# A change to a kernel

A Trainium2 kernel in raw Bass. Each change is traced through the code before it is run; then its result is given, and at the end why.

## The inputs

From the reference program:

~~~python
kernel_name = 'mk_gps_d1_gnn_r8_c4d255'
~~~

The reference program's inputs, by name, type and shape:

~~~text
x: float32 [6250, 256]
src: int32 [206250]
dst: int32 [206250]
edge_attr_16: float32 [206250, 16]
edge_attr_4: float32 [206250, 4]
L0_gnn_W_n: float32 [256, 256]
L0_gnn_attn_l: float32 [8, 32, 4]
L0_gnn_attn_r: float32 [8, 32, 4]
L0_gnn_attn_m: float32 [8, 16, 4]
L0_mix_Wqkv: float32 [256, 768]
L0_mix_Wout: float32 [256, 256]
L0_mix_gamma: float32 [256]
L0_ffn_Wr: float32 [256, 8]
L0_ffn_br: float32 [8]
L0_ffn_W1: float32 [8, 256, 256]
L0_ffn_b1: float32 [8, 256]
L0_ffn_g1: float32 [8, 256]
L0_ffn_be1: float32 [8, 256]
L0_ffn_m1: float32 [8, 256]
L0_ffn_v1: float32 [8, 256]
L0_ffn_W2: float32 [8, 256, 256]
L0_ffn_b2: float32 [8, 256]
L0_ffn_g2: float32 [8, 256]
L0_ffn_be2: float32 [8, 256]
L0_ffn_m2: float32 [8, 256]
L0_ffn_v2: float32 [8, 256]
L0_ffn_Wo: float32 [8, 256, 256]
L0_ffn_bo: float32 [8, 256]
~~~

## The kernel

This version passes the check below. Parts that the changes do not touch are left out, as marked.

~~~python
from contextlib import ExitStack
from functools import partial
import concourse.bass as bass
from concourse import mybir
F32 = mybir.dt.float32
BF16 = mybir.dt.bfloat16
I32 = mybir.dt.int32
U16 = mybir.dt.uint16
F32R = mybir.dt.float32r
ALU = mybir.AluOpType
ACT = mybir.ActivationFunctionType
AX_X = mybir.AxisListType.X
RMAX = bass.bass_isa.ReduceOp.max
P = 128
N = 6250
NT = -(-N // P)
NP = NT * P
LAST = N - (NT - 1) * P
D = 256
KD = D // P
H = 8
DH = D // H
T = 4
HT = H * T
F = 16
E = 206250
C = 8
GE = C * P
G = -(-E // GE)
EP = G * GE
PAD_DST = 8191
NO_DST = 8190
V = G + NT - 1
VK = -(-V // P)
VP = VK * P
ROW = D + HT
HW = DH + 1
SUMS = H * HW + H
# ... lines 39 to 52 stand in the diff
XC = 7
BEFORE = 3
NEG = -1.0e30
SLOPE = 0.2
THIRD = 1.0 / 3.0
FIRST = 6
LEAD = 5
LN_EPS = 1e-5
BN_EPS = 1e-3
SCALE = DH ** -0.5
X = 8
EL = EP // P
class Kit:
    def __init__(self, nc, ctx):
        self.nc, self.ctx = nc, ctx
    def sb(self, name, shape, dt=F32):
        return self.ctx.enter_context(self.nc.sbuf_tensor(name, shape, dt))
    def ps(self, name, shape, dt=F32):
        return self.ctx.enter_context(self.nc.psum_tensor(name, shape, dt))
    def sem(self, name):
        return self.ctx.enter_context(self.nc.semaphore(name))
def row_of(t, n=1):
    return bass.ds(t, n)
def settle(eng):
    eng.nop(nofuse=True)
def later(t):
    return not (isinstance(t, int) and t < 2)
def tiles(eng, *stages, between=None, unrolled=False, at=(), start=None):
    def step(t, s):
        for body, lag in stages:
            if isinstance(t, int) and not 0 <= t - lag < NT:
                continue
            body(t - lag, (s + lag) % 2)
    for t in range(5):
        step(t, t % 2)
        if start and t == 0:
            start()
    if between:
        between()
    if unrolled:
        for t in range(5, NT):
            step(t, t % 2)
            if t in at:
                at[t]()
    else:
        with eng.Fori(0, (NT - 5) // 2) as k:
            for u in (0, 1):
# ... lines 100 to 116 stand in the diff
        self.ident = kit.sb("ident", [P, P])
        self.identb = kit.sb("identb", [P, P], BF16)
        self.pcol_i = kit.sb("pcol_i", [P, 1], I32)
        self.bdm = kit.sb("bdm", [C * F, C * HT])
class Carried(Constants):
    def __init__(self, nc, ctx, constants):
        kit = Kit(nc, ctx)
        self.ident, self.identb = constants.ident, constants.identb
        self.pcol_i, self.bdm = constants.pcol_i, constants.bdm
        self.vg, self.vt, self.vslot, self.vready = (
            kit.sb(n, [1, VP], I32) for n in ("vg", "vt", "vslot", "vready"))
        self.gvisit = kit.sb("gvisit", [1, G - 1], I32)
        self.tvb = kit.sb("tvb", [P, VP + 1])
        self.near = kit.sb("near", [P, NEAR * C], I32)
def phase_nodes(nc, io, scr, kept_on):
    with ExitStack() as ctx:
        kit = Kit(nc, ctx)
        sb, ps, sem = kit.sb, kit.ps, kit.sem
        with ExitStack() as early:
            starts, d_lin, dp_lin = (
                early.enter_context(nc.sbuf_tensor(n, [P, EL], I32)) for n in ("starts", "d_lin", "dp_lin"))
            d16 = early.enter_context(nc.sbuf_tensor("d16", [P, EL], U16))
            pen = early.enter_context(nc.sbuf_tensor("pen", [P, EL], BF16))
            gcol, gcol_t, gcol_n = (early.enter_context(nc.sbuf_tensor(n, [P, 2], I32)) for n in ("gcol", "gcol_t", "gcol_n"))
            gcol_b = early.enter_context(nc.sbuf_tensor("gcol_b", [P, 2], F32))
            grow_n = early.enter_context(nc.sbuf_tensor("grow_n", [1, G - 1], I32))
            vrow = early.enter_context(nc.sbuf_tensor("vrow", [P, VP], I32))
            vrow_f = early.enter_context(nc.sbuf_tensor("vrow_f", [P, VP], F32))
            passed = early.enter_context(nc.sbuf_tensor("passed", [P, 2, VP], BF16))
            ones = early.enter_context(nc.sbuf_tensor("ones", [P, P], BF16))
            quot = early.enter_context(nc.sbuf_tensor("quot", [1, VP], I32))
            tile_f = early.enter_context(nc.sbuf_tensor("tile_f", [1, VP], F32))
# ... lines 149 to 153 left out
        mixw = sb("mixw", [P, KD, D])
        qT = sb("qT", [P, 2, KD, P])
        mixo = sb("mixo", [P, 2, D])
        kexp = sb("kexp", [P, XB, D])
        mixf = kexp
        with ExitStack() as early:
            er3 = early.enter_context(nc.sbuf_tensor("er3", [P, NT, 3 * HT], BF16))
        vtile = sb("vtile", [P, NT, D + 1])
        xq = sb("xq", [P, NT, D])
        wqkv = sb("wqkv", [P, KD, 3 * D])
        wout = sb("wout", [P, KD, D])
        gamma = sb("gamma", [P, D])
        ident, identb, pcol_i, bdm = kept_on.ident, kept_on.identb, kept_on.pcol_i, kept_on.bdm
        group_i, tile_i, slot, upto, grow = kept_on.vg, kept_on.vt, kept_on.vslot, kept_on.vready, kept_on.gvisit
        eps = sb("eps", [P, 1])
        st = sb("st", [P, 2, 6])
        mv = sb("mv", [P, 2, 2])
        rstd = sb("rstd", [P, 2, 1])
        er_f = sb("er_f", [P, NT, HT])
        kmax = sb("kmax", [P, D])
        colmax = sb("colmax", [P, KD])
        ctx_sb = sb("ctx_sb", [P, KD, P])
        ctxT = sb("ctxT", [P, KD, P])
        rsum = sb("rsum", [P, KD])
        qmax = sb("qmax", [P, 2, H])
        qsum = sb("qsum", [P, 2, H])
        qrs = sb("qrs", [P, NT, H])
        pidx = sb("pidx", [P, PRE * C], I32)
        cen = sb("cen", [P, P])
# ... lines 183 to 189 stand in the diff
        ps_v = [ps(f"ps_v{i}", [P, 512]) for i in range(2)]
        ps_out = ps_v + ps_qk
        ps_row = ps_ft + [ps_qk[1], ps_v[1]]
        weights_in = sem("n_weights_in")
        late_in = sem("n_late_in")
        made = sem("n_made")
        xT_in = [sem(f"n_xT_in{i}") for i in range(2)]
        mean_ps = sem("n_mean_ps")
        centered = sem("n_centered")
        attn_wc = sem("n_attn_wc")
        x_in = [sem(f"n_x_in{i}") for i in range(XB)]
        stats = sem("n_stats")
        var_ok = sem("n_var_ok")
        std = sem("n_std")
        rstd_ok = sem("n_rstd_ok")
        turn_ps = sem("n_turn_ps")
        turn_ok = sem("n_turn_ok")
        proj = sem("n_proj")
        trow_ok = sem("n_trow_ok")
        qkv = sem("n_qkv")
        kept = sem("n_kept")
        er_step = sem("n_er_step")
        table_out = [sem(f"n_table_out{i}") for i in range(XB)]
        kmax_ok = sem("n_kmax_ok")
        kmaxT_ps = sem("n_kmaxT_ps")
        colmax_ok = sem("n_colmax_ok")
        kmaxb_ok = sem("n_kmaxb_ok")
        ksub = sem("n_ksub")
        kexp_ok = sem("n_kexp_ok")
# ... lines 219 to 238 left out
        step = sem("e_step")
# ... lines 240 to 245 left out
        UNIT, READY = 9, 11
# ... lines 247 to 252 left out
        def _(sp):
# ... lines 254 to 293 left out
            sp.dma_start(kept_on.tvb[:, 1:VP + 1], scr["visit_tile_f"].rearrange("(a n) -> a n", a=1)
                         .broadcast_to([P, VP])).then_inc(stored, 16)
# ... lines 296 to 321 left out
            for i in range(2):
                sp.wait_ge(ahead_out[i], 16 * len(range(i, PRE, 2)))
            sp.wait_ge(stored, 16 * (STORED + 3))
            for i in range(XB):
                sp.wait_ge(mix_out[i], 16 * len(range(i, NT, XB)))
        @block.gpsimd
        def _(pool):
            pool.memset(ident[:, :], 0.0).then_inc(made, 1)
            pool.memset(cen[:, :], 1.0 / D).then_inc(made, 1)
            pool.memset(eps[:, :], LN_EPS).then_inc(made, 1)
            pool.memset(vtile[:, :, D:D + 1], 1.0).then_inc(made, 1)
            pool.iota(grow_n[:, :], pattern=[[1, G - 1]], base=1, channel_multiplier=0).then_inc(made, 1)
            pool.iota(gcol_n[:, :], pattern=[[P, 2]], base=1, channel_multiplier=1).then_inc(made, 1)
            pool.iota(vrow[:, :], pattern=[[1, VP]], base=0, channel_multiplier=0).then_inc(made, 1)
            pool.memset(ones[:, :], 1.0).then_inc(made, 1)
            pool.iota(pcol_i[:, :], pattern=[[0, 1]], base=0, channel_multiplier=1).then_inc(made, 1)
            pool.wait_ge(made, UNIT)
            pool.affine_select(out=ident[:, :], in_=ident[:, :], compare_op=ALU.not_equal, fill=1.0,
                               base=0, pattern=[[-1, P]], channel_multiplier=1).then_inc(made, 1)
            pool.affine_select(out=vtile[:, NT - 1, D:D + 1], in_=vtile[:, NT - 1, D:D + 1], compare_op=ALU.is_ge,
                               fill=0.0, base=LAST - 1, pattern=[[0, 1]],
                               channel_multiplier=-1).then_inc(made, 1)
            pool.wait_ge(made, READY)
            pool.tensor_copy(identb[:, :], ident[:, :]).then_inc(made, 1)
            def store_table(t, s):
                pool.wait_ge(trow_ok, t * 2 + 1)
                if t >= XB:
                    pool.wait_ge(table_out[t % XB], 16 * (t // XB))
                pool.dma_start(scr["table"][t], trow[:, t % XR, :]).then_inc(table_out[t % XB], 16)
            tiles(pool, (store_table, 0), unrolled=True)
# ... lines 352 to 358 stand in the diff
                for c in range(C):
                    pool.indirect_dma_start(
# ... lines 361 to 367 stand in the diff
        def _(act):
            act.wait_ge(mean_ps, 1)
            for k in range(KD):
                act.copy(wcat[:, k, D:D + 2 * HT], ps_ft[k][:, 0:2 * HT]).then_inc(attn_wc, 1)
            act.wait_ge(made, UNIT)
            def spread(t, s):
                act.wait_ge(var_ok, t + 1)
                act.activation(rstd_x[:, t:t + 1], mv[:, s, 1:2], ACT.Sqrt, bias=eps[:, 0:1]).then_inc(std, 1)
            def keep_row(t, s):
                act.wait_ge(proj, t + 1)
                act.wait_ge(rstd_ok, t + 1)
                if t >= XR:
                    act.wait_ge(table_out[t % XB], 16 * ((t - XR) // XB + 1))
                act.mul(trow[:, t % XR, :], ps_row[t % 4][:, 0:ROW], rstd_x[:, t:t + 1]).then_inc(trow_ok, 1)
                act.mul(er_f[:, t, :], ps_row[t % 4][:, ROW:ROW + HT], rstd_x[:, t:t + 1]).then_inc(trow_ok, 1)
            tiles(act, (spread, 0), (keep_row, 2), unrolled=True)
            act.wait_ge(stored, 16 * STORED)
            act.wait_ge(made, READY)
            def keep(t, s):
                act.wait_ge(qkv, t + 1)
                settle(act)
                act.mul(flat(ktile, t), ps_qk[s][:, D:2 * D], rstd_x[:, row_of(t)]).then_inc(kept, 1)
                act.mul(flat(xq, t), ps_qk[s][:, 0:D], rstd_x[:, row_of(t)]).then_inc(kept, 1)
                act.mul(vtile[:, row_of(t), 0:D].rearrange("p a n -> p (a n)"), ps_v[s][:, 0:D],
                        rstd_x[:, row_of(t)]).then_inc(kept, 1)
            def exp_q(t, s):
                act.wait_ge(qsub, t + 1)
                settle(act)
                act.activation(flat(xq, t), flat(xq, t), ACT.Exp).then_inc(qexp, 1)
            tiles(act, (keep, 0), (exp_q, 1))
# ... lines 398 to 411 left out
        def _(dve):
# ... lines 413 to 433 left out
                                  ALU.subtract).then_inc(centered, 1)
            def edge_tables():
                dve.wait_ge(dst_in, 16 * 5)
                dve.wait_ge(made, UNIT)
                dve.tensor_copy(vrow_f[:, :], vrow[:, :]).then_inc(step, 1)
                dve.tensor_single_scalar(gcol_t[:, 0:1], gcol[:, 0:1], 7, ALU.arith_shift_right).then_inc(step, 1)
                dve.tensor_single_scalar(gcol_t[0:REST, 1:2], gcol[0:REST, 1:2], 7, ALU.arith_shift_right).then_inc(step, 1)
                dve.tensor_single_scalar(grow[:, :], grow[:, :], 7, ALU.arith_shift_right).then_inc(step, 1)
                dve.wait_ge(step, 4)
                for c, n in ((0, P), (1, REST)):
                    dve.tensor_tensor(gcol_b[0:n, c:c + 1], gcol_t[0:n, c:c + 1], gcol_n[0:n, c:c + 1],
                                      ALU.add).then_inc(step, 1)
                dve.tensor_tensor(grow[:, :], grow[:, :], grow_n[:, :], ALU.add).then_inc(step, 1)
                dve.wait_ge(step, 7)
                for c, n in ((0, P), (1, REST)):
                    dve.tensor_scalar(passed[0:n, c, :], vrow_f[0:n, :], gcol_b[0:n, c:c + 1], None,
                                      ALU.is_ge).then_inc(passed_ok, 1)
            def short_dst():
                dve.tensor_copy(d16[:, :], d_lin[:, :]).then_inc(derived, 1)
            def run_starts():
                dve.tensor_tensor(starts[:, :], d_lin[:, :], dp_lin[:, :], ALU.not_equal).then_inc(step, 1)
            def penalties():
                dve.wait_ge(step, 8)
                dve.tensor_scalar(pen[:, :], starts[:, :], NEG, None, ALU.mult).then_inc(derived, 1)
            def visit_rows():
                count = ps_qk[0][0:1, 0:VP]
                dve.wait_ge(counted, 1)
                dve.tensor_copy(group_i[:, :], count).then_inc(step, 1)
                dve.tensor_tensor(tile_f[:, :], vrow_f[0:1, :], count, ALU.subtract).then_inc(step, 1)
# ... lines 463 to 469 stand in the diff
                dve.tensor_scalar(quot[:, :], quot[:, :], GSLOTS, None, ALU.mult).then_inc(step, 1)
                dve.wait_ge(step, 15)
                dve.tensor_tensor(slot[:, :], group_i[:, :], quot[:, :], ALU.subtract).then_inc(visits_ok, 1)
            tiles(dve, (measure, 0), (norm, 1), unrolled=True,
                  at={14: edge_tables, 16: short_dst, 18: run_starts, 20: penalties, 27: visit_rows, 36: partial(center_qk, 0),
                      38: partial(center_qk, 1), 40: partial(center_v, 0), 42: partial(center_v, 1)}, start=center_weights)
            def heads(t):
                return xq[:, row_of(t), :].rearrange("p a (h d) -> p (a h) d", h=H)
            def maxima(t, s):
                kk = flat(ktile, t)
                dve.wait_ge(kept, t * 3 + 2)
                if isinstance(t, int) and t == 0:
                    dve.tensor_copy(kmax[:, :], kk).then_inc(kmax_ok, 1)
                else:
                    dve.wait_ge(kmax_ok, t)
                    dve.tensor_tensor(kmax[:, :], kmax[:, :], kk, ALU.max).then_inc(kmax_ok, 1)
                dve.tensor_reduce(qmax[:, s, :], heads(t), AX_X, ALU.max).then_inc(qmax_ok, 1)
                dve.wait_ge(qmax_ok, t + 1)
                dve.tensor_tensor(heads(t), heads(t), qmax[:, s, :].unsqueeze(2).broadcast_to([P, H, DH]),
                                  ALU.subtract).then_inc(qsub, 1)
            def sum_q(t, s):
                dve.wait_ge(qexp, t + 1)
                settle(dve)
                dve.tensor_reduce(qsum[:, s, :], heads(t), AX_X, ALU.add).then_inc(qsum_ok, 1)
                dve.wait_ge(qsum_ok, t + 1)
                dve.reciprocal(flat(qrs, t), qsum[:, s, :]).then_inc(qrec, 1)
            tiles(dve, (maxima, 0), (sum_q, 2))
            dve.memset(ctx_sb[:, :, :], 0.0).then_inc(ctx_c, 1)
            dve.wait_ge(trow_ok, 2 * NT)
# ... lines 499 to 509 left out
            dve.tensor_reduce(colmax[:, :], ps_tr[0][:, :, :], AX_X, ALU.max).then_inc(colmax_ok, 1)
# ... lines 511 to 520 left out
            def soften(t, s):
                dve.tensor_tensor(heads(t), heads(t), flat(qrs, t).unsqueeze(2).broadcast_to([P, H, DH]),
                                  ALU.mult).then_inc(qsm_ok, 1)
# ... lines 524 to 538 left out
            for c in range(KD):
                dve.tensor_scalar(mixw[:, c, :], ps_qk[c][:, 0:D], rsum[:, c:c + 1], SCALE,
                                  ALU.mult, ALU.mult).then_inc(mixw_ok, 1)
# ... lines 542 to 548 left out
            def finish(t, s):
                dve.wait_ge(var_ok, t + (NT + 1))
                dve.scalar_tensor_tensor(mixo[:, s, :], ps_out[t % 4][:, 0:D], mv[:, s, 0:1], gamma[:, :],
                                         ALU.subtract, ALU.mult).then_inc(ln_n, 1)
# ... lines 553 to 559 left out
                dve.scalar_tensor_tensor(mixf[:, t % XB, :], mixo[:, s, :], rstd[:, s, 0:1], ktile[:, t, :],
                                         ALU.mult, ALU.add).then_inc(mixf_ok, 1)
# ... lines 562 to 564 left out
        def _(pe):
# ... lines 566 to 572 left out
            pe.wait_ge(made, READY)
# ... lines 574 to 587 left out
            def count_visits():
                pe.wait_ge(passed_ok, 2)
                pe.matmul(ps_qk[0][:, 0:VP], ones[:, :], passed[:, 0, :], start=True, stop=False)
                pe.matmul(ps_qk[0][:, 0:VP], ones[0:REST, :], passed[0:REST, 1, :], start=False, stop=True) \
# ... lines 592 to 631 left out
                last.then_inc(ctx_mm, 1)
            pe.wait_ge(ctx_c, 1 + 2 * 4)
            for c in range(KD):
                last = pe.transpose(ps_tr[0][:, c, :], ctx_sb[:, c, :], ident[:, :])
            last.then_inc(ctxT_ps, 1)
            pe.wait_ge(ctxT_ok, 1)
            for c in range(KD):
                last = pe.matmul(ps_qk[c][:, 0:D], ctxT[:, c, :], wout[:, c, :], start=True, stop=True)
            last.then_inc(mix_mm, 1)
            pe.wait_ge(mixw_ok, KD)
            def turn_q(t, s):
                pe.wait_ge(qsm_ok, t + 1)
                if later(t):
                    pe.wait_ge(turn_ok, t - 1)
                settle(pe)
                for k in range(KD):
                    last = pe.transpose(ps_tr[s][:, k, :], part(xq, t, k), ident[:, :])
                last.then_inc(turn_ps, 1)
            def attend(t, s):
                pe.wait_ge(turn_ok, t + 1)
                if t >= 4:
                    pe.wait_ge(ln_n, t - 3)
                for k in range(KD):
                    last = pe.matmul(ps_out[t % 4][:, 0:D], qT[:, s, k, :], mixw[:, k, :],
                                     start=(k == 0), stop=(k == KD - 1))
                last.then_inc(out_mm, 1)
            tiles(pe, (turn_q, 0), (attend, 1), unrolled=True)
def phase_edges(nc, io, scr, kept_on):
    with ExitStack() as ctx:
        kit = Kit(nc, ctx)
# ... lines 662 to 668 stand in the diff
        pcol = sb("pcol", [P, 1])
        idx = sb("idx", [P, (G - NEAR) * C], I32)
        edge = sb("edge", [P, SLOTS, 2, EDGE])
        dme = sb("dme", [P, SLOTS, 2, C])
        d16r = sb("d16r", [P, SLOTS, 2, GE], U16)
        penr = sb("penr", [2 * H, SLOTS, GE + 1], BF16)
        er3 = sb("er3e", [P, SLOTS, 2, 3 * HT], BF16)
        gat = sb("gat", [P, GSLOTS, C, ROW])
        ohT = sb("ohT", [P, 2, 2, GE], BF16)
        oh = sb("oh", [P, SLOTS, 2, C, P])
        zm = sb("zm", [P, 2 * C * HT])
        lg = sb("lg", [P, 2 * C * H])
        e = sb("e", [P, C * 2 * H])
        runm = sb("runm", [2 * H, GE])
        dlt = sb("dlt", [P, 2, C * 2 * H])
        msg = sb("msg", [P, 4, C, SUMS])
        acc = sb("acc", [P, 4, SUMS])
        absn = sb("absn", [P, 2, H])
        gmax = sb("gmax", [P, 2, H])
# ... lines 688 to 694 stand in the diff
        ps_p = ps_m[:, 4 * C * H:6 * C * H]
        ps_o = ps("ps_o", [P, C, P], BF16)
        ps_s2 = ps("ps_s2", [P, 2, 512])
        ps_s = [ps_s2[:, i, :] for i in range(2)]
        idx_in = sem("g_idx_in")
        setup = sem("g_setup")
        in_ = [sem(f"g_in{i}") for i in range(SLOTS)]
        gathered = [sem(f"g_gathered{i}") for i in range(GSLOTS)]
        ready = sem("g_ready")
        ohT_ok = sem("g_ohT_ok")
        oh_ps = sem("g_oh_ps")
        oh_ok = sem("g_oh_ok")
        z_mm = sem("g_z_mm")
        zm_ok = sem("g_zm_ok")
        ends_ok = sem("g_ends_ok")
        lg_ok = sem("g_lg_ok")
        e_ok = sem("g_e_ok")
        eT_ps = sem("g_eT_ps")
        runf_ok = sem("g_runf_ok")
        runm_ok = sem("g_runm_ok")
        m_ps = sem("g_m_ps")
        dlt_ok = sem("g_dlt_ok")
        mend_ok = sem("g_mend_ok")
        p_ok = sem("g_p_ok")
        msg_ok = sem("g_msg_ok")
        sums = sem("g_sums")
        small = sem("g_small")
        max_ok = sem("g_max_ok")
        dd_ok = sem("g_dd_ok")
        sc_ok = sem("g_sc_ok")
        tmp_ok = sem("g_tmp_ok")
# ... lines 726 to 732 stand in the diff
            return isinstance(k, int) and k < low
        def pairs(eng, step, after):
            for k in range(LEAD):
                step(k, k % SLOTS)
            with eng.Fori(0, (K - LEAD) // SLOTS - 1) as i:
                for u in range(SLOTS):
                    step(i * SLOTS + (LEAD + u), (LEAD + u) % SLOTS)
            for k in range(K - SLOTS, K + after):
                step(k, k % SLOTS)
        assert (K - LEAD) % SLOTS == 0
        def loaded(k, s):
            return (k - s) * (4 * LOADS) + 16 * LOADS
        @block.sync
        def _(sp):
            def of_visit(table, v, most):
                return sp.value_load(table[0:1, row_of(v)], min_val=0, max_val=most)
            def load(g, t, s, j):
                sp.dma_start(edge[:, s, j, :], io["edge"][row_of(g), :, :].rearrange("a p c -> (a p) c")).then_inc(in_[s], 16)
                sp.dma_start(d16r[:, s, j, :], scr["dst16"].rearrange("(g n) -> g n", n=GE)[row_of(g), :]
                             .broadcast_to([P, GE])).then_inc(in_[s], 16)
                sp.dma_start(penr[H * j:H * j + H, s, :], scr["pen"][row_of(g * GE, GE + 1)].rearrange("(a n) -> a n", a=1)
                             .broadcast_to([H, GE + 1])).then_inc(in_[s], 16)
                sp.dma_start(er3[:, s, j, :], scr["er"][:, row_of(t), :].rearrange("p a c -> p (a c)")).then_inc(in_[s], 16)
            def loads(k, s):
                at = [(of_visit(vg, k * 2 + j, G - 1), of_visit(vt, k * 2 + j, NT - 1)) for j in range(2)]
                if not (isinstance(k, int) and k < SLOTS):
                    sp.wait_ge(mend_ok, k - (SLOTS - 1))
                    sp.wait_ge(z_mm, k - (SLOTS - 1))
                    settle(sp)
                for j in range(2):
                    load(*at[j], s, j)
            def store(w, q, j):
                t = of_visit(vt, w * 2 + j, NT - 1)
                sp.wait_ge(acc_ok, w * 2 + (j + 1))
                settle(sp)
                if j == 1:
                    sp.wait_ge(acc_out[2 * q], (w - q) * 8 + 16)
                elif not known(w, 1):
                    sp.wait_ge(acc_out[2 * (1 - q) + 1], w * 8 + q * 8)
                settle(sp)
                sp.dma_start(scr["acc"][row_of(t), :, :].rearrange("a p c -> (a p) c"),
                             acc[:, 2 * q + j, :]).then_inc(acc_out[2 * q + j], 16)
            for k in range(SLOTS):
                loads(k, k)
                if k == 0:
                    sp.dma_start(idx[:, :], io["src"][:, NEAR * C:]).then_inc(idx_in, 16)
            def step(k, s):
                if not known(k, 3):
                    store(k - 3, (s + 1) % 2, 1)
                if not (isinstance(k, int) and k + SLOTS >= K):
                    loads(k + SLOTS, s)
                if not (known(k, 2) or isinstance(k, int) and k >= K + 2):
                    store(k - 2, s % 2, 0)
            pairs(sp, step, 3)
            for i in range(4):
# ... lines 788 to 794 stand in the diff
                pool.indirect_dma_start(
# ... lines 796 to 802 stand in the diff
                settle(pool)
            def load_ahead(g):
                s = g % GSLOTS
                pool.dma_start(gat[:, s, :, :].rearrange("p c n -> p (c n)"),
                               scr["ahead"][AHEAD.index(g)]).then_inc(gathered[s], 16)
            def landed(g):
                parts = sum(1 if f in AHEAD else C for f in range(g % GSLOTS, g + 1, GSLOTS))
                pool.wait_ge(gathered[g % GSLOTS], 16 * parts)
                pool.nop(nofuse=True).then_inc(ready, 1)
            told = 0
            for g in range(G):
                if g == NEAR:
                    pool.wait_ge(idx_in, 16)
                if g in AHEAD and g > 1:
                    continue
                slot_free(g)
                if g in AHEAD:
                    load_ahead(g)
                else:
                    for c in range(C):
                        gather(g, c)
                        if c == C // 2 - 1:
                            while told < g:
                                landed(told)
                                told += 1
                            if g + 1 in AHEAD:
                                slot_free(g + 1)
                                load_ahead(g + 1)
            while told < G:
                landed(told)
                told += 1
        @block.scalar
        def _(act):
            def heads(t, col):
                return t[:, col:col + HW]
            def one_hot(k, s, j):
                act.wait_ge(oh_ps, k * 2 + (j + 1))
                if not known(k, SLOTS):
                    act.wait_ge(sums, k * 2 - (2 * SLOTS - 2))
                act.copy(oh[:, s, j, :, :], ps_o[:, 0:C, :]).then_inc(oh_ok, 1)
            def take_sums(w, j):
# ... lines 844 to 846 left out
                if not known(w, 1):
# ... lines 848 to 851 left out
            def rescale(w, q, j):
                new, old = 2 * q + j, (2 * q + j + 3) % 4
                if j == 1 or not known(w, 1):
                    act.wait_ge(acc_ok, w * 2 + j)
                for h in range(H):
                    cols = slice(h * HW, h * HW + HW)
                    act.mul(acc[:, new, cols], acc[:, old, cols], sc[:, j, 0, h:h + 1]).then_inc(scaled, 1)
            def weights(k, s):
                q = s % 2
                act.wait_ge(dlt_ok, k + 1)
                act.wait_ge(mend_ok, k + 1)
                act.activation(ps_p, dlt[:, q, :], ACT.Exp, scale=THIRD).then_inc(p_ok, 1)
                act.activation(
                    msg[:, 2 * q:2 * q + 2, :, 0:H * HW].rearrange("p j c (h w) -> p j c h w", w=HW)[:, :, :, :, DH],
                    dlt[:, q, :].rearrange("p (c j h) -> p j c h", j=2, h=H), ACT.Exp, scale=THIRD).then_inc(p_ok, 1)
            one_hot(0, 0, 0)
            one_hot(0, 0, 1)
            def step(k, s):
                merging = not known(k, 2)
                more = not (isinstance(k, int) and k + 1 >= K)
                if merging:
                    take_sums(k - 2, 0)
                    take_sums(k - 2, 1)
                if more:
                    one_hot(k + 1, (s + 1) % SLOTS, 0)
                if merging:
                    rescale(k - 2, s % 2, 0)
                if more:
                    one_hot(k + 1, (s + 1) % SLOTS, 1)
                if merging:
                    rescale(k - 2, s % 2, 1)
                if not (isinstance(k, int) and k >= K):
                    weights(k, s)
            pairs(act, step, 2)
        @block.vector
# ... lines 887 to 896 stand in the diff
            dve.wait_ge(setup, 7)
            def select(k, s, visits=(0, 1)):
                q = s % 2
                dve.wait_ge(in_[s], loaded(k, s))
                if not known(k, 2):
                    dve.wait_ge(oh_ps, k * 2 - 2)
                for j in visits:
                    dve.tensor_scalar(ohT[:, q, j, :], d16r[:, s, j, :], nodeid[:, row_of(k * 2 + j)], None,
                                      ALU.is_equal).then_inc(ohT_ok, 1)
            def logits(k, s):
                dve.wait_ge(z_mm, k + 1)
                for j in range(2):
                    cols = slice(j * C * HT, (j + 1) * C * HT)
                    dve.tensor_tensor(
                        zm[:, :].rearrange("p (c j h t) -> p j c h t", c=C, j=2, h=H)[:, j, :, :, :],
                        ps_z[:, cols].rearrange("p (c h t) -> p c h t", c=C, h=H),
                        edge[:, s, j, P:P + C * T].rearrange("p (c t) -> p c t", t=T).unsqueeze(2)
                        .broadcast_to([P, C, H, T]),
                        ALU.mult).then_inc(zm_ok, 1)
            def run_ends(k, s):
                dve.tensor_tensor(dme[:, s, :, :], edge[:, s, :, P + C * T:P + C * T + C].bitcast(I32),
                                  edge[:, s, :, P + C * T + C:EDGE].bitcast(I32), ALU.not_equal).then_inc(ends_ok, 1)
            def over_terms(k):
                dve.wait_ge(zm_ok, k * 2 + 2)
                dve.tensor_reduce(lg[:, :], zm[:, :].rearrange("p (n t) -> p n t", t=T), AX_X, ALU.add).then_inc(lg_ok, 1)
            def leak(k):
                dve.wait_ge(lg_ok, k + 1)
                dve.scalar_tensor_tensor(e[:, :], lg[:, :], SLOPE, lg[:, :], ALU.mult, ALU.max).then_inc(e_ok, 1)
            def absent(w):
                dve.wait_ge(sums, w * 2 + 2)
                dve.tensor_scalar(absn[:, :, :], ps_s2[:, :, 0:H * HW].rearrange("p j (h w) -> p j h w", w=HW)[:, :, :, DH],
                                  0.5, NEG, ALU.is_lt, ALU.mult).then_inc(small, 1)
            def group_maxima(w):
                dve.wait_ge(small, w * 2 + 1)
                dve.tensor_tensor(gmax[:, :, :], ps_s2[:, :, H * HW:SUMS], absn[:, :, :], ALU.add).then_inc(small, 1)
            def maxima_of(b):
                return acc[:, b, H * HW:SUMS]
            def new_maximum(w, q, j):
                if not known(w, 2):
                    dve.wait_ge(acc_out[2 * q + j], (w - q) * 8)
                dve.scalar_tensor_tensor(maxima_of(2 * q + j), maxima_of((2 * q + j + 3) % 4), fresh[:, row_of(w * 2 + j)],
                                         gmax[:, j, :], ALU.add, ALU.max).then_inc(max_ok, 1)
            def old_below(w, q, j):
                dve.scalar_tensor_tensor(dd[:, j, 0, :], maxima_of((2 * q + j + 3) % 4), fresh[:, row_of(w * 2 + j)],
                                         maxima_of(2 * q + j), ALU.add, ALU.subtract).then_inc(dd_ok, 1)
            def group_below(q):
                dve.tensor_tensor(dd[:, :, 1, :], gmax[:, :, :], acc[:, 2 * q:2 * q + 2, H * HW:SUMS],
                                  ALU.subtract).then_inc(dd_ok, 1)
            def join(w, q, j):
                dve.wait_ge(tmp_ok, w * (2 * H) + (j + 1) * H)
                dve.wait_ge(scaled, w * (2 * H) + (j + 1) * H)
                dve.tensor_tensor(acc[:, 2 * q + j, 0:H * HW], acc[:, 2 * q + j, 0:H * HW], tmp[:, j, :],
                                  ALU.add).then_inc(acc_ok, 1)
            def slot_of(k, j):
                return dve.value_load(vslot[0:1, row_of(k * 2 + j)], min_val=0, max_val=GSLOTS - 1)
            def messages(k, s, j, at):
                b = 2 * (s % 2) + j
                dve.wait_ge(p_ok, k * 2 + 1)
                m4 = msg[:, b, :, 0:H * HW].rearrange("p c (h w) -> p c h w", w=HW)
                dve.tensor_tensor(m4[:, :, :, 0:DH],
                                  gat[:, row_of(at), :, 0:D].rearrange("p a c (h d) -> p (a c) h d", h=H),
                                  ps_p.rearrange("p (c j h) -> p c j h", j=2, h=H)[:, :, j, :].unsqueeze(3)
                                  .broadcast_to([P, C, H, DH]),
                                  ALU.mult).then_inc(msg_ok, 1)
            def scans(k, s):
                dve.wait_ge(eT_ps, k + 1)
                dve.tensor_tensor_scan(ps_e[0:2 * H, 0:GE], penr[:, s, 0:GE], ps_e[0:2 * H, 0:GE], NEG,
                                       ALU.add, ALU.max).then_inc(runf_ok, 1)
                if not known(k, 1):
                    dve.wait_ge(m_ps, k)
                dve.wait_ge(runf_ok, k + 1)
                dve.tensor_tensor_scan(runm[:, ::-1], penr[:, s, GE:0:-1], ps_e[0:2 * H, GE - 1::-1], NEG,
                                       ALU.add, ALU.max).then_inc(runm_ok, 1)
            def differences(k, s):
                q = s % 2
                dve.wait_ge(m_ps, k + 1)
                dve.tensor_tensor(dlt[:, q, :], e[:, :], ps_m[:, 0:2 * C * H], ALU.subtract).then_inc(dlt_ok, 1)
                dve.wait_ge(ends_ok, k + 1)
                dve.tensor_tensor(msg[:, 2 * q:2 * q + 2, :, H * HW:SUMS],
                                  ps_m[:, 0:2 * C * H].rearrange("p (c j h) -> p j c h", j=2, h=H),
                                  dme[:, s, :, :].unsqueeze(3).broadcast_to([P, 2, C, H]),
                                  ALU.mult).then_inc(mend_ok, 1)
# ... lines 979 to 983 left out
            def step(k, s):
# ... lines 985 to 987 left out
                joining = not known(k, 2)
                merging = not (known(k, 1) or isinstance(k, int) and k > K)
# ... lines 990 to 1030 left out
            pairs(dve, step, 2)
        @block.tensor
        def _(pe):
            def turn_one_hot(k, s, j):
                if j == 1 or not known(k, 1):
# ... lines 1036 to 1040 left out
            def edge_terms(k, s):
                if not known(k, 1):
# ... lines 1043 to 1054 left out
            def slots_of(k):
                at = [pe.value_load(vslot[0:1, row_of(k * 2 + j)], min_val=0, max_val=GSLOTS - 1) for j in range(2)]
# ... lines 1057 to 1064 left out
            def turn_logits(k, s):
                pe.wait_ge(e_ok, k + 1)
                if not known(k, 1):
# ... lines 1068 to 1071 left out
            def turn_maxima(k, s):
                pe.wait_ge(runm_ok, k + 1)
                if not known(k, 1):
# ... lines 1075 to 1081 left out
            def segment_sums(k, s, j, chunks):
                if chunks[0] == 0:
# ... lines 1084 to 1087 left out
                    if not known(k, 1):
# ... lines 1089 to 1100 left out
            def step(k, s):
                alive = not (isinstance(k, int) and k >= K)
                more = not (isinstance(k, int) and k + 1 >= K)
                summing = not known(k, 1) and not (isinstance(k, int) and k > K)
# ... lines 1105 to 1125 left out
            pairs(pe, step, 2)
def phase_ffn(nc, io, scr, kept_on):
    B = 4
# ... lines 1129 to 1131 left out
    with ExitStack() as ctx:
        kit = Kit(nc, ctx)
        sb, ps, sem = kit.sb, kit.ps, kit.sem
# ... lines 1135 to 1264 left out
        def _(sp):
# ... lines 1266 to 1296 left out
        def _(pool):
# ... lines 1298 to 1319 left out
        def _(act):
# ... lines 1321 to 1363 left out
        def _(dve):
            def scales():
# ... lines 1366 to 1371 left out
                for layer in range(2):
                    dve.tensor_tensor(sc[:, layer, :], sc[:, layer, :], bn[:, 5 * layer + 1, :], ALU.mult).then_inc(bn_step, 1)
                dve.wait_ge(bn_step, 5)
                dve.tensor_tensor(sh[:, :, :], sh[:, :, :], sc[:, :, :], ALU.mult).then_inc(bn_step, 1)
                dve.wait_ge(bn_step, 6)
                for layer in range(2):
                    dve.tensor_tensor(sh[:, layer, :], sh[:, layer, :], bn[:, 5 * layer + 2, :], ALU.add).then_inc(bn_ok, 1)
# ... lines 1379 to 1388 left out
            def prepare(b, s, n, x):
                heads = am[:, 0:n, 0:H * HW].rearrange("p a (h w) -> p a h w", w=HW)
                if x == 0:
# ... lines 1392 to 1396 left out
                    for a in range(n):
                        dve.tensor_tensor(x2[:, s, a, :].rearrange("p (h d) -> p h d", h=H), heads[:, a, :, 0:DH],
                                          rs[:, a, :].unsqueeze(2).broadcast_to([P, H, DH]), ALU.mult).then_inc(v_ok, 1)
                    dve.wait_ge(v_ok, before(b) + n)
                    dve.tensor_tensor(x2[:, s, 0:n, :], x2[:, s, 0:n, :], xm[:, 0:n, :], ALU.add).then_inc(x2_ok, 1)
# ... lines 1402 to 1417 left out
                elif x == 1:
# ... lines 1419 to 1421 left out
                    for a in range(n):
                        dve.tensor_scalar(xn[:, a, :], x2[:, s, a, :], mv[:, a, 0:1], sd[:, a:a + 1],
                                          ALU.subtract, ALU.mult).then_inc(xn_ok, 1)
                elif x == 4:
# ... lines 1426 to 1428 left out
                    dve.tensor_tensor(lo[:, 0:n, :], ps_t[:, 0, 0:n * X].rearrange("p (a x) -> p a x", x=X),
                                      brb[:, :].unsqueeze(1).broadcast_to([P, n, X]), ALU.add).then_inc(lo_ok, 1)
                    dve.wait_ge(lo_ok, b + 1)
                    dve.tensor_reduce(lm[:, 0:n], lo[:, 0:n, :], AX_X, ALU.max).then_inc(lm_ok, 1)
# ... lines 1433 to 1437 left out
                elif x == 5:
                    dve.wait_ge(le_ok, b + 1)
                    dve.tensor_reduce(lm[:, 0:n], lo[:, 0:n, :], AX_X, ALU.add).then_inc(lsum_ok, 1)
# ... lines 1441 to 1443 left out
                    dve.tensor_tensor(w[:, s, 0:n, :], lo[:, 0:n, :], lm[:, 0:n].unsqueeze(2).broadcast_to([P, n, X]),
                                      ALU.mult).then_inc(lsum_ok, 1)
# ... lines 1446 to 1459 left out
                elif x == 7:
# ... lines 1461 to 1463 left out
                    dve.tensor_tensor(y[:, s, 0:n, :], bo_y[:, 0:n, :], x2[:, s, 0:n, :], ALU.add).then_inc(y0_ok, 1)
# ... lines 1465 to 1484 left out
            def down(b, s, n, x):
                for half in range(halves(n)):
# ... lines 1487 to 1491 left out
                    for a in range(2 * half, min(2 * half + 2, n)):
                        ins = dve.scalar_tensor_tensor(y[:, s, a, :], ps_y[:, a, :], w[:, s, a, x:x + 1],
                                                       y[:, s, a, :], ALU.mult, ALU.add)
# ... lines 1495 to 1497 left out
        def _(pe):
# ... lines 1499 to 1579 left out
SCRATCH = {
    "table": ((NT, P, ROW), F32), "er": ((P, NT, 3 * HT), BF16), "xmix": ((NT, P, D), F32),
    "dst16": ((EP,), U16), "pen": ((EP + 1,), BF16),
    "visit_tile_f": ((VP,), F32),
# ... lines 1584 to 1597 left out
def lay_out(i):
# ... lines 1599 to 1610 left out
    before = np.full(EP, -1, dst.dtype)
# ... lines 1612 to 1618 left out
    for h in range(H):
        rows = slice(DH * (h % 4), DH * (h % 4) + DH)
        attn_lr[rows, h // 4, T * h:T * h + T] = np.asarray(i["L0_gnn_attn_l"])[h]
        attn_lr[rows, h // 4, HT + T * h:HT + T * h + T] = np.asarray(i["L0_gnn_attn_r"])[h]
    attn_m = np.zeros((C, F, C, H, T), np.float32)
# ... lines 1624 to 1626 left out
    laid = {
        "x": xp.reshape(NT, P, D).transpose(1, 0, 2), "attn_lr": attn_lr, "attn_m": attn_m,
        "xT": xp.reshape(NT, P, KD, P).transpose(3, 0, 2, 1).reshape(P, NT, D), "W_nT": np.asarray(i["L0_gnn_W_n"]).T,
        "src": edges(i["src"]).reshape(G * C, P).T,
        "src_ahead": edges(i["src"]).reshape(G, C, P)[AHEAD].reshape(PRE * C, P).T,
        "edge": np.concatenate([
            edges(i["edge_attr_16"]).reshape(G, C, P, F).transpose(0, 1, 3, 2).reshape(G, C * F, P),
            edges(i["edge_attr_4"]).reshape(G, C, P, T).transpose(0, 2, 1, 3).reshape(G, P, C * T),
# ... lines 1635 to 1651 left out
~~~

## The check

Each version is built for the chip and then run in the instruction-level simulator with its race detector on. The run must end, and the outputs must be finite and agree with the reference within bounds. A version can fail by a data race, a semaphore race, a deadlock, NaN or inf, wrong values, a read of memory that it has not written, or a refusal by the build. The simulator fills memory that was never written with NaN and refuses most reads of bytes that still belong to an earlier tile.

## Change 1, to the kernel above

~~~diff
--- before.py
+++ after.py
@@ -39,14 +39,11 @@
 EDGE = P + C * T + 2 * C
 K = V // 2
 SLOTS = 4
-GSLOTS = 7
+GSLOTS = 8
 NEAR = 8
 PRE = 26
 EARLY = 18
 FIRST_BESIDE = 11
-REST_AFTER = 1
-RESTS = 1
-REST_WIDTH = 192
 AHEAD = [0, 1] + [8 + i * (G - 8) // (PRE - 2) for i in range(PRE - 2)]
 XB = 4
 XR = 16
@@ -100,17 +97,6 @@
                 step(k * 2 + (5 + u), (5 + u) % 2)
     for t in range(NT, NT + max(lag for _, lag in stages)):
         step(t, t % 2)
-class Rests:
-    def __init__(self, tile, rested, n):
-        self.tile, self.rested, self.n = tile, rested, n
-    def after(self, pool, c):
-        if c % REST_AFTER != REST_AFTER - 1:
-            return
-        for _ in range(RESTS):
-            if self.n:
-                pool.wait_ge(self.rested, self.n)
-            pool.memset(self.tile[:, :], 0.0).then_inc(self.rested, 1)
-            self.n += 1
 class Constants:
     def __init__(self, nc, ctx):
         kit = Kit(nc, ctx)
@@ -183,7 +169,6 @@
         rstd_x = sb("rstd_x", [P, NT])
         stage = sb("stage", [P, 2, C, ROW])
         trow = stage[:, :, :, :].rearrange("p a c n -> p (a c) n")
-        rest = sb("rest_n", [P, REST_WIDTH])
         ps_tr = [ps(f"ps_tr{i}", [P, KD, P]) for i in range(2)]
         ps_ft = [ps(f"ps_ft{i}", [P, 512]) for i in range(2)]
         ps_qk = [ps(f"ps_qk{i}", [P, 512]) for i in range(2)]
@@ -352,7 +337,6 @@
             pool.wait_ge(late_in, 16 * 4)
             for i in range(XB):
                 pool.wait_ge(table_out[i], 16 * len(range(i, NT, XB)))
-            rests = Rests(rest, made, READY + 1)
             def gather_ahead(i):
                 if i >= 2:
                     pool.wait_ge(ahead_out[i % 2], 16 * (i // 2))
@@ -361,7 +345,6 @@
                         out=stage[:, i % 2, c, :], out_offset=None, in_=scr["table_rows"],
                         in_offset=bass.IndirectOffsetOnAxis(ap=pidx[:, i * C + c:i * C + c + 1], axis=0),
                     ).then_inc(staged[i % 2], 16)
-                    rests.after(pool, c)
             for i in range(PRE):
                 gather_ahead(i)
         @block.scalar
@@ -463,7 +446,7 @@
                 dve.tensor_scalar(upto[:, :], count, 1.0, None, ALU.add).then_inc(step, 1)
                 dve.wait_ge(step, 11)
                 dve.tensor_copy(tile_i[:, :], tile_f[:, :]).then_inc(step, 1)
-                dve.tensor_scalar(quot[:, :], group_i[:, :], 293, None, ALU.mult).then_inc(step, 1)
+                dve.tensor_scalar(quot[:, :], group_i[:, :], 256, None, ALU.mult).then_inc(step, 1)
                 dve.wait_ge(step, 13)
                 dve.tensor_single_scalar(quot[:, :], quot[:, :], 11, ALU.arith_shift_right).then_inc(step, 1)
                 dve.wait_ge(step, 14)
@@ -662,7 +645,6 @@
         sb, ps, sem = kit.sb, kit.ps, kit.sem
         vg, vt, vslot, vready = kept_on.vg, kept_on.vt, kept_on.vslot, kept_on.vready
         gvisit, tvb, near = kept_on.gvisit, kept_on.tvb, kept_on.near
-        tbase = sb("tbase", [P, VP])
         nodeid = sb("nodeid", [P, VP])
         fresh = sb("fresh", [P, VP])
         ident, identb, pcol_i, bdm = kept_on.ident, kept_on.identb, kept_on.pcol_i, kept_on.bdm
@@ -688,7 +670,6 @@
         dd = sb("dd", [P, 2, 2, H])
         sc = sb("sc", [P, 2, 2, H])
         tmp = sb("tmp", [P, 2, H * HW])
-        rest = sb("rest_e", [P, REST_WIDTH])
         ps_z = ps("ps_z", [P, 2 * C * HT])
         ps_e = ps("ps_e", [P, 1024])
         ps_m = ps("ps_m", [P, 512])
@@ -726,7 +707,6 @@
         scaled = sem("g_scaled")
         acc_ok = sem("g_acc_ok")
         acc_out = [sem(f"g_acc_out{i}") for i in range(4)]
-        rested = sem("g_rested")
         LOADS = 8
         block = ctx.enter_context(nc.Block())
         def known(k, low):
@@ -788,7 +768,6 @@
                 sp.wait_ge(acc_out[i], 16 * len(range(i, V, 4)))
         @block.gpsimd
         def _(pool):
-            rests = Rests(rest, rested, 0)
             def gather(g, c):
                 s = g % GSLOTS
                 rows, at = (near, g * C + c) if g < NEAR else (idx, (g - NEAR) * C + c)
@@ -796,7 +775,6 @@
                     out=gat[:, s, c, :], out_offset=None, in_=scr["table_rows"],
                     in_offset=bass.IndirectOffsetOnAxis(ap=rows[:, at:at + 1], axis=0),
                 ).then_inc(gathered[s], 16)
-                rests.after(pool, c)
             def slot_free(g):
                 if g >= GSLOTS:
                     pool.wait_ge(msg_ok, pool.value_load(gvisit[0:1, g - GSLOTS:g - GSLOTS + 1], min_val=1, max_val=V))
@@ -887,10 +865,10 @@
         def _(dve):
             dve.memset(tvb[:, 0:1], -1.0).then_inc(setup, 1)
             dve.tensor_copy(pcol[:, :], pcol_i[:, :]).then_inc(setup, 1)
-            dve.tensor_scalar(tbase[:, :], tvb[:, 1:VP + 1], float(P), None, ALU.mult).then_inc(setup, 1)
+            dve.tensor_scalar(nodeid[:, :], tvb[:, 1:VP + 1], float(P), None, ALU.mult).then_inc(setup, 1)
             dve.memset(acc[:, :, :], 0.0).then_inc(setup, 1)
             dve.wait_ge(setup, 4)
-            dve.tensor_scalar(nodeid[:, :], tbase[:, :], pcol[:, 0:1], None, ALU.add).then_inc(setup, 1)
+            dve.tensor_scalar(nodeid[:, :], nodeid[:, :], pcol[:, 0:1], None, ALU.add).then_inc(setup, 1)
             dve.tensor_tensor(fresh[:, :], tvb[:, 1:VP + 1], tvb[:, 0:VP], ALU.not_equal).then_inc(setup, 1)
             dve.wait_ge(setup, 6)
             dve.tensor_scalar(fresh[:, :], fresh[:, :], 2.0 * NEG, None, ALU.mult).then_inc(setup, 1)
~~~

### Trace

1. The diff, hunk by hunk.
 - Constants: `GSLOTS` goes from 7 to 8, and `REST_AFTER`, `RESTS`, `REST_WIDTH` go.
 - Class `Rests` goes: a Pool memset after each gather, counted on a semaphore.
 - `phase_nodes`: tile `rest_n`, `rests = Rests(rest, made, READY + 1)` and `rests.after(pool, c)` go. Semaphore `made` is touched.
 - `visit_rows`: the multiplier on `quot` goes from 293 to 256.
 - `phase_edges`: `tbase`, `rest_e`, semaphore `rested` and the Pool rests go. `gat` grows by one slot.
 - Vector setup: `nodeid` takes the place of `tbase` as first output and is then updated in place.

2. Leftover names. Do any printed lines still use a removed name? `REST` in `gcol[0:REST, ...]` is a different name from `REST_AFTER`, `RESTS` and `REST_WIDTH`. Its definition is in none of the diff's removed lines. Every printed use of `rests`, `rest`, `rested` and `tbase` goes with its definition.

3. Space in `phase_edges`, bytes per partition. ROW = 256 + 32 = 288 and G = 202, NT = 49, V = 250, VP = 256.
 - Constants: ident 512, identb 256, pcol_i 4, bdm 1024, in all 1796.
 - Carried: four index rows 4096, gvisit 804, tvb 1028, near 256, giving 7980 with the constants.
 - Phase tiles: nodeid and fresh 2048, pcol 4, idx 194·8·4 = 6208, edge 4·2·176·4 = 5632, dme 256, d16r 16384, penr 8200, er3 1536, gat 8·8·288·4 = 73728.
 - Then ohT 8192, oh 16384, zm 2048, lg 512, e 512, runm 4096, dlt 1024, msg 4·8·272·4 = 34816, acc 4352, absn and gmax 128, dd and sc 256, tmp 2112. These phase tiles sum to 188428.
 - The total is 196408. The Trainium skill's SBUF page gives about 208 KiB usable, that is 212992, so about 16 KiB is spare. Even 192 KiB (196608) would hold it. The net growth is 9216 − 1024 − 768 = 7424, and PSUM does not change.

4. Slot numbers. Is `quot` still the floor of group / GSLOTS? 256·g shifted right by 11 is g shifted right by 3. For g = 0 it is 0; for g = 7, 1792 >> 11 = 0; for g = 8, 2048 >> 11 = 1; for g = 100, 25600 >> 11 = 12; for g = 201, 51456 >> 11 = 25. Then `quot * GSLOTS` is 200 and `slot` = 201 − 200 = 1, which equals 201 % 8 on Pool. Products stay far below 2^24, where the Vector engine's fp32 arithmetic is exact. `value_load(vslot..., max_val=GSLOTS - 1)` allows 7. The number of `step` increments is the same, so waits 11, 13, 14 and 15 keep their meaning.

5. Slot reuse. `slot_free(g)` waits for `msg_ok` to reach `gvisit[g - GSLOTS]` once g ≥ 8. The last index is 201 − 8 = 193, inside G − 1 = 201 entries. `gvisit[i]` is the first visit of group i + 1, i.e. the visits finished through group i, and does not depend on the ring size. For g = 8 (ahead) the wait is on entry 0, for g = 9 on entry 1, so slot 0 is refilled only after group 0's messages. The Tensor engine's reads of `gat` are in lines left out; in the printed chain `messages` waits for `p_ok`, behind `dlt_ok`, `m_ps` and the logits, which come after `z_mm`.

6. Could the larger ring deadlock with the ahead groups? AHEAD is 0, 1, 8, 16, 24, ..., 193. At g = 7, after chunk 3, `landed` has run for 0..6 and then `slot_free(8)` waits for group 0 to finish. Group 0's last visit may share a pair with group 1's first, and both are reported ready. At g = 8 the loop continues; at g = 9 `slot_free(9)` needs group 1, with 0..6 ready, and then `landed(7)` and `landed(8)` run after chunk 3. In mid-run, g = 104 preloads 105 after `landed` through 103 and needs only group 97. The group that the wait needs is always at least five groups behind what has been declared ready, so the wait is met.

7. Counts on `gathered`. For slot 0, `landed(8)` sums groups 0 and 8, both ahead: 2 parts, value 32. Load 8 is issued after `landed(0)`, so no later increment can fill the wait for group 0. Load 16 is issued while g = 15, after `landed` through 14, so group 8 is past. For slot 2, groups 2 and 10 give 16 parts, value 256. Group 10 is issued after `landed(2)`. Each slot therefore has one fill in flight at a wait. `idx_in` is awaited at `g == NEAR` before the `continue`, so group 9 reads loaded indices.

8. What waits left with the rests? In the nodes phase the first rest waited for `made` ≥ 12, i.e. for `pool.tensor_copy(identb...)`, but only Pool was held by it. Does a later reader of `identb` lose an order? A wait on Pool gives the Tensor engine no order by itself. After that copy Pool issues many DMAs, and the final rest increments in the old code were no more awaited than increment 12 is now. Printed waits elsewhere use UNIT = 9 and READY = 11, both reached independently of rests. The gathers are guarded by `late_in`, `table_out` and `ahead_out`, which stay. The line using `identb` on the Tensor engine, in `phase_edges`, is left out.

9. In the edges phase, rests waited only on `rested` and wrote only `rest_e`. No consumer of gather data depended on them: `gathered` counts and `slot_free` are untouched. Back-to-back Pool gathers go to separate `gat[:, s, c, :]` regions, so their completion order does not matter. The rests may have spaced descriptor generation, but their waits named no DMA semaphore and so bounded nothing.

10. The `nodeid` setup. Increments: tvb memset 1, pcol 2, nodeid product 3, acc memset 4. `dve.wait_ge(setup, 4)` sits between the product and the in-place add, so the same-engine read-after-write that the Trainium skill warns of is covered. Input and output overlap exactly, elementwise, with a per-partition scalar from `pcol`, ready at 2. All four increments must have arrived for 4 to be met. The add gives 5, `fresh` 6 and 7, and `select` runs after wait 7, so it sees 128·tile + p as before.

11. Weighing. The riskiest new access is a gather into slot 7 and the shifted reuse of slots by `g % 8`. It is closed by `slot_free`'s wait on `msg_ok` together with the exact 256 >> 11 division. Space closes by the sum. The remaining doubt is the left-out Tensor and block lines. The forecast is a pass.

Verdict before the run: it passes the check (chance of passing: 90 in 100).

### Result

The version was refused by the build.

~~~text
AssertionError: ran out of SBUF while allocating tensor tmp (dt.float32[128, 2, 264]); need 2112B, have 2016B (base=227328, top=229344)
  line 1627, in kernel: build(nc)
  line 1574, in build: phase_edges(nc, io, scr, carried)
  line 672, in phase_edges: tmp = sb("tmp", [P, 2, H * HW])
  line 66, in sb: return self.ctx.enter_context(self.nc.sbuf_tensor(name, shape, dt))
~~~

## Trying a fix

The allocator needs 2112 B per partition for `tmp` (2·264·4) but has 2016 B: base 227328, top 229344, a shortage of 96 B. `GSLOTS = 8` adds 8·288·4 = 9216 B to `gat`, allocated before `tmp`; dropping `tbase` returns only 1024 B there. `rest_e` came after `tmp`, so its 768 B do not help this allocation. Trace step 3 sums to 194296 B before `tmp`, 33032 B below the reported base; printed lines do not explain that gap, so the message decides. A repair must free 96 B and keep eight slots. `tvb`, printed as read only in the setup of this phase, can hold the node numbers once `fresh` has compared it, making `nodeid` needless. Shrinking the ring would undo the change.

~~~diff
--- before.py
+++ after.py
@@ -646,5 +646,4 @@
         vg, vt, vslot, vready = kept_on.vg, kept_on.vt, kept_on.vslot, kept_on.vready
         gvisit, tvb, near = kept_on.gvisit, kept_on.tvb, kept_on.near
-        nodeid = sb("nodeid", [P, VP])
         fresh = sb("fresh", [P, VP])
         ident, identb, pcol_i, bdm = kept_on.ident, kept_on.identb, kept_on.pcol_i, kept_on.bdm
@@ -866,11 +865,12 @@
             dve.memset(tvb[:, 0:1], -1.0).then_inc(setup, 1)
             dve.tensor_copy(pcol[:, :], pcol_i[:, :]).then_inc(setup, 1)
-            dve.tensor_scalar(nodeid[:, :], tvb[:, 1:VP + 1], float(P), None, ALU.mult).then_inc(setup, 1)
             dve.memset(acc[:, :, :], 0.0).then_inc(setup, 1)
+            dve.wait_ge(setup, 3)
+            dve.tensor_tensor(fresh[:, :], tvb[:, 1:VP + 1], tvb[:, 0:VP], ALU.not_equal).then_inc(setup, 1)
             dve.wait_ge(setup, 4)
-            dve.tensor_scalar(nodeid[:, :], nodeid[:, :], pcol[:, 0:1], None, ALU.add).then_inc(setup, 1)
-            dve.tensor_tensor(fresh[:, :], tvb[:, 1:VP + 1], tvb[:, 0:VP], ALU.not_equal).then_inc(setup, 1)
+            dve.tensor_scalar(tvb[:, 1:VP + 1], tvb[:, 1:VP + 1], float(P), None, ALU.mult).then_inc(setup, 1)
+            dve.tensor_scalar(fresh[:, :], fresh[:, :], 2.0 * NEG, None, ALU.mult).then_inc(setup, 1)
             dve.wait_ge(setup, 6)
-            dve.tensor_scalar(fresh[:, :], fresh[:, :], 2.0 * NEG, None, ALU.mult).then_inc(setup, 1)
+            dve.tensor_scalar(tvb[:, 1:VP + 1], tvb[:, 1:VP + 1], pcol[:, 0:1], None, ALU.add).then_inc(setup, 1)
             dve.wait_ge(setup, 7)
             def select(k, s, visits=(0, 1)):
@@ -880,5 +880,5 @@
                     dve.wait_ge(oh_ps, k * 2 - 2)
                 for j in visits:
-                    dve.tensor_scalar(ohT[:, q, j, :], d16r[:, s, j, :], nodeid[:, row_of(k * 2 + j)], None,
+                    dve.tensor_scalar(ohT[:, q, j, :], d16r[:, s, j, :], tvb[:, row_of(k * 2 + (j + 1))], None,
                                       ALU.is_equal).then_inc(ohT_ok, 1)
             def logits(k, s):
~~~

Removing `nodeid` frees 1024 B against the missing 96 B, so `tmp` fits with 928 B over. The comparison is finished at count 4 before `tvb` is overwritten, the product at 6 before the add, and the last increment still makes 7. `select` shifts its column by one, at most 250 of 257. The remaining risks are a left-out reader of `tvb` and a second fault hidden behind the refusal; both seem unlikely. Chance of passing: 86 in 100.

The patched version passed the check.

The run confirms that the build now fits and the check passes; the patched version was not run on a chip, and the hunks were tested only together. The patch cures the fault and keeps all eight slots; it gives up the tile numbers in `tvb` after setup, on a guess that no left-out line reads them. "printed lines do not explain that gap" is false: `oh` has no dtype, so `sb` makes it F32, twice step 3's size, which explains 16384 B of the 33032 B. Making `oh` BF16 is another place, if its left-out readers allow it.

## Why change 1 failed

The rule is a capacity limit, stated by the message. In `phase_edges`, `oh = sb("oh", [P, SLOTS, 2, C, P])` has no dtype, so `dt=F32` in `sb` makes it 4·2·8·128·4 = 32768 B. The carried and phase tiles up to `tmp` then sum to 210680 B.

The base in the message exceeds that by 16648 = 16384 + 264. The 16384 matches the DMA descriptor scratch of the Trainium skill's SBUF page. The message does not say where the 264 comes from; rounding behind `pcol_i`, `pcol`, `gvisit`, `tvb` and `penr` is a likely part of it.

Counted from the same base, `phase_edges` of the passing kernel ended at 222016, with 7328 B spare. That spare room protected it, and the change's net growth of 7424 B exceeds it.

On a chip. The build refuses this version, so no program exists and nothing reaches a chip.

The trace in hindsight. Step 3 went wrong. It wrote "oh 16384" and closed with "about 16 KiB is spare". It took `oh` for a BF16 tile without checking its declaration; `ohT` and `ps_o` name `BF16`, but `oh` names no type.

With the F32 size its total becomes 212792, which is 200 B under the 212992 it used as limit. At that distance, the exact base and the exact top decide. "Even 192 KiB (196608) would hold it" was false as well, since 212792 is above 196608. The raw sum alone still fits; the message shows 32 B less at the top, and the base leaves 264 B more below `tmp`.

The growth of 7424 B was correct. Step 11's "Space closes by the sum" repeated the error. The findings on slot division, reuse, `gathered` counts and `nodeid` stand against the printed lines, and none bears on this refusal. The patched version passed with the eight slots and the new division in place, though it no longer has `nodeid`.

To carry over. When a change makes the SBUF use of a phase grow, sum every tile that is open at the same time with its declared dtype, default included, and count the scratch; when the raw total comes within a few hundred bytes of the limit, count per-tile rounding too and go by the allocator's exact base and top.
